# A change to a kernel

A Trainium2 kernel in raw Bass. Each change is traced through the code before it is run; then its result is given, and at the end why.

## The inputs

From the reference program:

~~~python
kernel_name = 'mk_flamingo_gated_d4_seqx_r8_6d53f1'
~~~

The reference program's inputs, by name, type and shape:

~~~text
x: float32 [16, 256, 128]
ctx_1024: float32 [16, 64, 128]
mask_Bx1xSxS2_ik1: int32 [16, 1, 256, 64]
g_xattn: float32 [4]
g_ffn: float32 [4]
L0_xattn_WQ: float32 [16, 128, 64]
L0_xattn_WK: float32 [16, 128, 64]
L0_xattn_WV: float32 [16, 128, 64]
L0_xattn_WO: float32 [1024, 128]
L0_ffn_weight: float32 [128, 128]
L0_ffn_bias: float32 [128]
L0_ffn_delta_w: float32 [128, 4]
L0_ffn_delta_act: float32 [1]
L1_xattn_Wv: float32 [8, 8]
L1_xattn_Wk: float32 [8, 8]
L1_xattn_Wq: float32 [8, 8]
L1_ffn_proj: float32 [128, 16]
L1_ffn_C1: float32 [16, 64]
L1_ffn_Win1: float32 [129, 64]
L1_ffn_Wout1: float32 [512, 64]
L1_ffn_C2: float32 [16, 64]
L1_ffn_Win2: float32 [513, 64]
L1_ffn_Wout2: float32 [128, 64]
L2_xattn_w_sim: float32 [384]
L2_xattn_b_sim: float32 [1]
L2_xattn_W_qv: float32 [512, 128]
L2_xattn_b_qv: float32 [128]
L2_ffn_input_ids: int32 [2, 64]
L2_ffn_gate_w: float32 [16, 128]
L2_ffn_gate_b: float32 [16]
L2_ffn_w13: float32 [16, 128, 128]
L2_ffn_w2: float32 [16, 128, 64]
L2_ffn_w13_s: float32 [128, 128]
L2_ffn_w2_s: float32 [128, 64]
L3_xattn_Wq: float32 [128, 128]
L3_xattn_bq: float32 [128]
L3_xattn_Wk: float32 [128, 128]
L3_xattn_bk: float32 [128]
L3_xattn_Wv: float32 [128, 128]
L3_xattn_bv: float32 [128]
L3_xattn_Wp: float32 [128, 128]
L3_xattn_bp: float32 [128]
L3_ffn_Wg: float32 [128, 8]
L3_ffn_W_in: float32 [8, 128, 512]
L3_ffn_W_out: float32 [8, 256, 128]
~~~

## The kernel

This version passes the check below. Parts that the changes do not touch are left out, as marked.

~~~python
import concourse.bass as bass
from concourse import mybir
from contextlib import ExitStack
class Steps:
    def __init__(self, eng, sem):
        self.eng, self.sem, self.n, self.base = eng, sem, 0, 0
    def __call__(self, ins):
        ins.then_inc(self.sem, 1)
        self.n += 1
        self.eng.wait_ge(self.sem, self.base + self.n)
    def loop(self, start, end, per, body):
        before = self.n
# ... lines 13 to 17 left out
def flamingo_stack(nc, A, out):
    f32, bf16, i32, u32 = mybir.dt.float32, mybir.dt.bfloat16, mybir.dt.int32, mybir.dt.uint32
    ALU, ACT, AX = mybir.AluOpType, mybir.ActivationFunctionType, mybir.AxisListType
    MUL, ADD, SUB, MAX, MIN = ALU.mult, ALU.add, ALU.subtract, ALU.max, ALU.min
    ds = bass.ds
    B, S, D, T = 16, 256, 128, 64
    NT = B * S // 128
    H, HD = 16, D // 16
    TPG = 4
    NG = NT // TPG
    BPG = TPG * 128 // S
    GW = TPG * 128
    HT = H * T
# ... lines 31 to 38 left out
    with ctx:
# ... lines 40 to 48 left out
        mean, rstd = sb("mean", [128, NT]), sb("rstd", [128, NT])
        lnt = sb("lnt", [128, 4, NT])
        ctxT = sb("ctxT", [128, B * T])
        big_a, big_b = sb("big_a", [128, B * HT]), sb("big_b", [128, B * HT])
        att = sb("att", [128, 4 * HT])
        probs = att[:, 0:2 * HT].rearrange("p (j n) -> p j n", j=2)
        probsT = att[:, 2 * HT:4 * HT].rearrange("p (j n) -> p j n", j=2)
        vals = sb("vals", [128, 8, 128])
        xn = sb("xn", [128, 2, TPG, D])
        xnT = sb("xnT", [128, 2, GW])
# ... lines 59 to 64 left out
        ident = sb("ident", [128, 128])
# ... lines 66 to 71 left out
        msplit, msplitT = sb("msplit", [128, 2, 128], bf16), sb("msplitT", [128, S], bf16)
# ... lines 73 to 85 left out
        wq0, wq0T = sb("wq0", [128, D]), sb("wq0T", [128, D])
# ... lines 87 to 89 left out
        psum = ctx.enter_context(nc.psum_tensor("bank", [128, 8 * 512], f32))
        bank = [psum[:, 512 * i:512 * (i + 1)] for i in range(8)]
# ... lines 92 to 99 left out
        g_built, stats_ready = sem("g_built"), sem("stats_ready")
        biased, masked = sem("biased"), sem("masked")
        layer_done = sem("layer_done")
# ... lines 103 to 125 left out
        att_sems, narrow = Att(), Narrow()
        front_sems = Front()
        q_done, q_xT, q_xT_evac, q_o, q_o_read = sem("q_done"), sem("q_xT"), sem("q_xT_evac"), sem("q_o"), sem("q_o_read")
        SHIFTED, HALVED, EARLY = 3, 6, 7
        def turned_to(g, half=1):
            return 2 * g + half + 1 if g < HALVED else HALVED + g + 1
        def readied(g):
            return SHIFTED + g
# ... lines 134 to 173 left out
        def scratch(store, at, parts, *shape):
            n = 1
            for k in shape:
                n *= k
            v = store[0:parts, at:at + n]
            names = " ".join("abcd"[:len(shape)])
            return v.rearrange(f"p ({names}) -> p {names}", **dict(zip("abcd", shape))) if len(shape) > 1 else v
# ... lines 181 to 202 left out
        u2, g2, rb = scratch(big_a, 12288, 128, NG, D), scratch(big_a, 14336, 128, B * T), scratch(big_a, 6144, 96, B * T)
        rb3, w2x = big_a[0:96, 15360:15360 + B * T // 2].bitcast(bf16), scratch(big_a, 15872, 128, 3, 32)
# ... lines 205 to 245 left out
        notmask = big_a[:, B * S:B * S * 3 // 2].bitcast(bf16).rearrange("p (b s) -> p b s", b=B)
        pT = att[:, 0:2 * HT].rearrange("p (i c s) -> p i c s", i=4, c=2)
        qT = vals[:, 4:8, :].rearrange("p (n a) d -> p n (a d)", n=2)
        SETTLED, FIRST_NORMED, FIRST_SIMILAR = NT - TPG, 3 * TPG, 5 * TPG
# ... lines 250 to 255 stand in the diff
        small = scratch(big_a, 4096, 128, 8, NT)
        a4, aT = scratch(big_a, 4352, 128, TPG, 128), scratch(big_a, 4864, 48, GW)
        g1s, g2s, z1s, z2s = (scratch(big_a, 5376 + 512 * k, 128, GW) for k in range(4))
        estats = scratch(big_a, 7424, 128, NT, 6)
# ... lines 260 to 265 left out
        g1, g3 = (store[:, 0:B * HT // 2].rearrange("p (b n) -> p b n", b=B) for store in (big_b, big_a))
        @block.sync
        def _(sp):
            for dst, src in ((wkT, "wkT0"), (wqT, "wqT0")):
                sp.dma_start(dst, A[src]).then_inc(dma_wqk, 16)
            for dst, src in ((wvT, "wvT0"), (wo, "wo0")):
                sp.dma_start(dst, A[src]).then_inc(dma_wvo, 16)
            sp.dma_start(ctxT[:, :], A["ctxT"]).then_inc(dma_ctx, 16)
            sp.dma_start(x[:, 0:TPG, :], A["x"][:, 0:TPG, :]).then_inc(dma_x_first, 16)
            for dst, src in ((head_of, "head_of"), (tg, "gates"), (ident, "ident"), (identb, "identb"), (tri, "tri"),
                             (onesb, "onesb")):
                sp.dma_start(dst[:, :], A[src]).then_inc(dma_const, 16)
# ... lines 278 to 345 left out
        def _(pe):
# ... lines 347 to 369 left out
            def layer1_key(n):
# ... lines 371 to 374 left out
                src = ctxT[:, n * 512:(n + 1) * 512] if n < 2 else keys_mid[n % 2]
# ... lines 376 to 380 left out
            def half_transposes(g, half):
                pe.wait_ge(q_done, 2 * g + 2)
                for j in range(2):
                    mm = nc.tensor.transpose(bank[6][:, j * 128:(j + 1) * 128], xn[:, 1, 2 * half + j], ident[:, :])
                mm.then_inc(q_xT, 1)
            def half_products(g, half):
                pe.wait_ge(q_xT_evac, turned_to(g, half))
                if g or half:
                    pe.wait_ge(q_o_read, turned_to(g, half) - 1)
                for j in range(2):
                    at = (2 * half + j) * 128
                    mm = nc.tensor.matmul(bank[7][:, (1 + j) * 128:(2 + j) * 128], xnT[:, 1, at:at + 128], wq0T[:, :],
                                          start=True, stop=True)
                mm.then_inc(q_o, 1)
            def attention0(s, G):
# ... lines 396 to 423 left out
                def shift(b):
# ... lines 425 to 430 left out
                def values(b):
                    for r in (1, 0):
                        if b and r == 0:
                            pe.wait_ge(s.o_read, 2 * b)
                        for par in range(2):
                            mm = nc.tensor.matmul(bank[4 + r][64 * par:64 * par + 64, :], ctxT[:, b * T:(b + 1) * T],
                                                  wvo[:, par, 4 * r:4 * r + 4], start=True, stop=True)
                        mm.then_inc(s.v, 1)
# ... lines 439 to 475 left out
                for b in range(B):
# ... lines 477 to 485 left out
                    pe.wait_ge(s.normed, 2 * b + 1)
# ... lines 487 to 490 left out
                    if b > 4:
# ... lines 492 to 497 stand in the diff
                    chunk_transposes(1, 0)
# ... lines 499 to 505 left out
                    if b + 1 < B:
# ... lines 507 to 513 stand in the diff
                def to_features(b):
                    pe.wait_ge(s.xn, t0 + b + 1)
                    if b and not wide:
                        pe.wait_ge(s.xT_evac, t0 + b)
# ... lines 518 to 520 left out
                        pe.wait_ge(s.p_read, b - 3)
                    if b == 2 and wide:
# ... lines 523 to 529 stand in the diff
                    dst = bank[7][:, S:2 * S] if b < 2 else bank[6][:, 0:S]
                    nc.tensor.matmul(dst, wblk[:, 1], xnT[:, b % 2, 0:S], start=True, stop=True).then_inc(s.q, 1)
                def natural(b, j):
                    pe.wait_ge(s.q_evac if wide else s.xT_evac, b + 1)
                    if b or j:
                        pe.wait_ge(s.free, 2 * t0 + 2 * b + j)
                    if b and j == 0 and wide:
                        pe.wait_ge(s.nmT_evac, t0 + b)
# ... lines 538 to 549 left out
                def turned(b):
                    if b:
# ... lines 552 to 558 stand in the diff
                            nc.tensor.matmul(bank[i][:, c * S:(c + 1) * S], G[rows_i, b, at:at + 128], feat(b)[rows_i, :],
                                             start=c == 0, stop=False, skip_group_check=True)
# ... lines 561 to 566 left out
                def maxima_transposes(b):
                    pe.wait_ge(s.split, t0 + b + 1)
                    if not wide:
                        pe.wait_ge(s.xT_evac, min(b + 2, B))
                    nmT = (bank[4][:, 0:128] if wide else bank[6][:, S:S + 128]).bitcast(bf16)
                    for j in range(2):
                        mm = nc.tensor.transpose(nmT[:, j * 128:(j + 1) * 128], msplit[:, j], identb[:, :])
                    mm.then_inc(s.nmT, 1)
                def shift(b):
                    pe.wait_ge(s.nmT_evac, t0 + b + 1)
                    for c in range(2):
                        for i in range(4):
                            rows_i = slice(32 * i, 32 * i + 8)
                            mm = nc.tensor.matmul(bank[i][:, c * S:(c + 1) * S], sel[rows_i, c * 128:(c + 1) * 128],
                                                  msplitT[rows_i, :], start=False, stop=True, skip_group_check=True)
                    mm.then_inc(s.shifted, 1)
                def values(b):
                    if wide:
# ... lines 585 to 590 stand in the diff
                    for a in range(2):
                        mm = nc.tensor.matmul(bank[5 if wide else 0][64 * a:64 * a + 64, 0:128], ctxT[:, b * T:(b + 1) * T], wblk[:, 2],
                                              start=True, stop=True)
                    mm.then_inc(s.v, 1)
                def weighted(b):
# ... lines 596 to 601 stand in the diff
                            mm = nc.tensor.matmul(bank[7][32 * i:32 * i + 32, c * S:(c + 1) * S], vz[:, b % 2, 2 * i + c],
                                                  pT[:, i, c], start=True, stop=True)
# ... lines 604 to 642 left out
                        ranks((b - 2) // 2, bank[6][:, 400:472])
                    projection(b)
# ... lines 645 to 659 stand in the diff
                        if b + 2 < B:
                            to_features(b + 2)
                        if b + 1 < B:
                            values(b + 1)
# ... lines 664 to 672 left out
                def layer3():
                    last = NC2 * NG - LAG
# ... lines 675 to 714 left out
                    ranks(NB3 - 1, bank[3][:, 0:72])
# ... lines 716 to 730 stand in the diff
                                     start=k == 0, stop=False)
                nc.tensor.matmul(dst.rearrange("p (a k d) -> p a k d", a=1, k=4), ones[:, :],
# ... lines 733 to 752 stand in the diff
                    for k in range(2):
                        mm = nc.tensor.matmul(bank[4 + k], notmask[halves[k], 0, 0:128], negI[halves[k], :],
                                              start=False, stop=True)
# ... lines 756 to 781 stand in the diff
                    for j in range(TPG):
                        mm = nc.tensor.transpose(bank[0][:, j * 128:(j + 1) * 128], a4[:, j], ident[:, :])
                    mm.then_inc(r_aT, 1)
                def features(g):
                    if g in (0, 1, 2):
                        pe.wait_ge(front_sems.xn, g + 1)
                    else:
                        pe.wait_ge(r_xn, g - 2)
                    if g > 1:
                        pe.wait_ge(front_sems.xT_evac, g - 1)
# ... lines 792 to 794 left out
                    mm.then_inc(front_sems.xT, 1)
                def logits(g):
                    pe.wait_ge(front_sems.xT_evac, g + 1)
# ... lines 798 to 986 left out
            def warm_array(n, at):
                for _ in range(n):
                    nc.tensor.matmul(bank[at][:, :], identb[:, :], negI[:, :], start=True, stop=True)
# ... lines 990 to 1006 left out
                    pe.wait_ge(front_sems.xn, F2S["xn"] + g + 1)
# ... lines 1008 to 1015 left out
                    pe.wait_ge(front_sems.xT_evac, F2S["xT_evac"] + g + 1)
# ... lines 1017 to 1067 left out
            def experts3():
                chunks = CHUNKS3
                def features(q):
# ... lines 1071 to 1076 left out
                    mm.then_inc(m.xT, 1)
                def up(q):
                    ex, i, n = chunks[q]
                    pe.wait_ge(m.xT_evac, T3 + q + 1)
# ... lines 1081 to 1090 left out
                def down(q):
                    ex, i, n = chunks[q]
                    pe.wait_ge(e.act, e3["act"] + 2 * q + 2)
                    if q:
                        pe.wait_ge(e.o_read, e3["o_read"] + q)
# ... lines 1096 to 1106 left out
                    up(q)
                    down(q - 1)
# ... lines 1109 to 1118 stand in the diff
            mumoe(features_s, similarities)
            pe.wait_ge(dma_w[1], 4 * 16)
            pe.wait_ge(dma_blk, 32)
            down2 = experts2(similarity_turns)
            pe.wait_ge(g_built, 2 * B)
# ... lines 1124 to 1129 left out
        def _(act):
            def fold_weights():
                for n in range(0, 8, 2):
                    act.wait_ge(kernel0_mm, n + 1)
                    act.wait_ge(kernel0_evac, n)
                    src = bank[n][:, :]
                    if n < 4:
                        nc.scalar.copy(wqkT[:, 4 * n:4 * n + 4], src.rearrange("p (h d) -> p h d", h=4)).then_inc(kernel0_evac, 1)
# ... lines 1138 to 1156 left out
            def ffn_norms(g):
                act.wait_ge(att_sems.ready, readied(g))
                if g > 1:
                    act.wait_ge(q_done, 2 * g - 2)
                for j in range(TPG):
                    t = TPG * g + j
                    ins = nc.scalar.activation(unrounded[:, g % 2, j], x[:, t], ACT.Identity, bias=lnt[:, 2, t:t + 1],
                                               scale=rstd[:, t:t + 1])
                ins.then_inc(q_normed, 1)
# ... lines 1166 to 1175 left out
            def attention0(s):
# ... lines 1177 to 1186 left out
                def feature_evac(b):
                    act.wait_ge(s.xT, b + 1)
                    nc.scalar.copy(xnT[:, 0, 0:S], bank[6][:, 0:S]).then_inc(s.xT_evac, 1)
# ... lines 1190 to 1192 left out
                def maxima_evac(b):
                    act.wait_ge(s.nmT, b + 1)
                    nc.scalar.copy(msplitT[:, 0:128], bank[6][:, S:S + 64].bitcast(bf16)).then_inc(s.nmT_evac, 1)
# ... lines 1196 to 1229 left out
                for b in range(B):
# ... lines 1231 to 1246 left out
                    turned_evac(b, 0)
# ... lines 1248 to 1253 stand in the diff
                    turned_evac(b, 3)
            def narrow_attention(L, s, scale):
                wide, t0 = L == 3, 0 if L == 1 else B
                def feature_evac(b):
                    act.wait_ge(s.xT, t0 + b + 1)
                    nc.scalar.copy(xnT[:, (b if wide else b + 1) % 2, 0:S],
                                   bank[7 if wide and b < 2 else 6][:, 0:S]).then_inc(s.xT_evac, 1)
                def query_evac(b):
                    act.wait_ge(s.q, b + 1)
                    nc.scalar.activation(qT[:, b % 2], bank[7][:, S:2 * S] if b < 2 else bank[6][:, 0:S], ACT.Identity,
                                         bias=colb[:, COL_BQ:COL_BQ + 1]).then_inc(s.q_evac, 1)
                def maxima_evac(b):
                    act.wait_ge(s.nmT, t0 + b + 1)
                    nmT = bank[4][:, 0:128] if wide else bank[6][:, S:S + 128]
                    nc.scalar.copy(msplitT[:, :], nmT.bitcast(bf16)).then_inc(s.nmT_evac, 1)
# ... lines 1269 to 1273 left out
                def output_evac(b):
                    act.wait_ge(s.o, t0 + b + 1)
                    nc.scalar.copy(oF.rearrange("p c s -> p (c s)"), bank[7]).then_inc(s.o_evac, 1)
# ... lines 1277 to 1291 stand in the diff
                    if b + 2 < B:
                        feature_evac(b + 2)
# ... lines 1294 to 1303 left out
                    nc.scalar.activation(pr, pr, ACT.Exp).then_inc(k3.softmax, 1)
# ... lines 1305 to 1328 stand in the diff
                    nc.scalar.copy(aT, bank[0][0:48, :]).then_inc(r_aT_evac, 1)
                def rank_gates(g, k):
                    act.wait_ge(r_g, g + 1)
                    nc.scalar.copy((g1s, g2s)[k], bank[1 + k][:, :]).then_inc(r_g_evac, 1)
                def feature_evac(g):
                    act.wait_ge(front_sems.xT, g + 1)
                    nc.scalar.copy(xnT_all[:, g * GW:(g + 1) * GW], bank[4 + g % 2 if g < NG - 1 else 7][:, :]) \
                        .then_inc(front_sems.xT_evac, 1)
# ... lines 1337 to 1418 left out
                    act.wait_ge(front_sems.xT, F2S["xT"] + g + 1)
# ... lines 1420 to 1488 left out
            def ln_roots(n):
                nc.scalar.activation(warm[:, n:n + 1], ones[0:1, 0:1], ACT.Sqrt)
                act.wait_ge(ln_var, n - 1)
                nc.scalar.activation(rstd[:, :], lnt[:, 3], ACT.Sqrt).then_inc(ln_root, 1)
# ... lines 1493 to 1495 left out
            attention0(att_sems)
            quantised_ffn()
            narrow_attention(1, narrow, D ** -0.5)
            act.wait_ge(layer_done, 3)
# ... lines 1500 to 1506 left out
        def _(pool):
            step = Steps(pool, pool_step)
            def spread_keys(G):
                with pool.Fori(0, B) as b:
                    nc.gpsimd.tensor_tensor(G[:, ds(b, 1), :].rearrange("p a (h t) -> p (a h) t", h=H // 2),
                                            khat[:, ds(b * T, T)].unsqueeze(1).broadcast_to([128, H // 2, T]),
                                            head8[:, :].unsqueeze(2).broadcast_to([128, H // 2, T]), MUL).then_inc(g_built, 1)
            def attention_norms(n, s):
# ... lines 1515 to 1524 stand in the diff
                    if 2 * b == SETTLED:
# ... lines 1526 to 1529 left out
                    ins.then_inc(s.xn, 1)
                    if n == 2:
                        pool.wait_ge(s.xn, t0 + b + 1)
# ... lines 1533 to 1539 left out
            def similarity_keys():
                step(nc.gpsimd.memset(w2x, 0.0))
                nc.gpsimd.tensor_copy(w2x[:, :, 0:1], colb[:, COL_W2:COL_W2 + 1].unsqueeze(1).broadcast_to([128, 3, 1])) \
# ... lines 1543 to 1554 stand in the diff
                step(tt(spread, ve, vo, ADD))
                step(ts(spread, spread, 1.0 / D, LN_EPS, MUL, ADD))
                step(tt(square, apart, apart, MUL))
                step(ts(square, square, 0.25, None, MUL))
                step(tt(v, spread, square, ADD))
                step(ts(r.bitcast(i32), v.bitcast(i32), -0.5, float(0x5f3759df), MUL, ADD))
                for _ in range(3):
                    step(tt(apart, r, r, MUL))
# ... lines 1563 to 1570 stand in the diff
                nc.gpsimd.tensor_tensor(blocks, blocks, qsc[:, g % 2, 2, :].unsqueeze(2).broadcast_to([128, 16, 32]),
                                        MUL).then_inc(q_done, 1)
# ... lines 1573 to 1580 left out
            def attention0(s):
                for b in range(B):
                    if b > 1 and b % 2 == 0:
                        statistics0(b // 2 - 1)
                    if b == 3:
# ... lines 1586 to 1592 stand in the diff
                        unscaled((b - 3) // 2)
# ... lines 1594 to 1604 stand in the diff
                step(nc.gpsimd.memset(a4, 0.0))
                step(nc.gpsimd.memset(scan0, 1.0))
                nc.gpsimd.memset(scan0[:, :, 0:1], 0.0).then_inc(pool_set, 1)
                pool.wait_ge(stats_ready, 3)
                def norms(g):
                    pool.wait_ge(front_sems.xT, g - 1)
# ... lines 1611 to 1666 left out
                        pool.wait_ge(front_sems.xT, F2S["xT"] + g - 1)
# ... lines 1668 to 1738 left out
        def _(dve):
            step = Steps(dve, dve_step)
            tensor_scalar, tensor_tensor, stt = (nc.vector.tensor_scalar, nc.vector.tensor_tensor,
# ... lines 1742 to 1744 left out
            def fold_weights():
                for n in range(1, 8, 2):
                    dve.wait_ge(kernel0_mm, n + 1)
                    dve.wait_ge(kernel0_evac, n)
                    src = bank[n][:, :]
# ... lines 1750 to 1775 left out
            def moments_of(tiles):
                me, ve, mo, vo = (part(stats[:, :, k], tiles) for k in (1, 2, 4, 5))
                step(tensor_tensor(part(lnt[:, 0], tiles), me, mo, SUB))
                step(tensor_tensor(part(mean, tiles), me, mo, ADD))
                step(tensor_scalar(part(mean, tiles), part(mean, tiles), 0.5, None, MUL))
                step(tensor_tensor(part(lnt[:, 1], tiles), ve, vo, ADD))
                step(stt(part(lnt[:, 2], tiles), part(lnt[:, 0], tiles), 0.25, part(lnt[:, 0], tiles), MUL, MUL))
            def first_root(tiles):
                v, r = part(lnt[:, 3], tiles), part(rstd, tiles)
                step(stt(v, part(lnt[:, 1], tiles), 1.0 / D, part(lnt[:, 2], tiles), MUL, ADD))
                step(tensor_scalar(v, v, LN_EPS, None, ADD))
                step(tensor_scalar(r.bitcast(i32), v.bitcast(i32), -0.5, float(0x5f3759df), MUL, ADD))
            def better_root(tiles):
                v, r, w = part(lnt[:, 3], tiles), part(rstd, tiles), part(lnt[:, 0], tiles)
                step(tensor_tensor(w, r, r, MUL))
                step(stt(w, w, -0.5, v, MUL, MUL))
                step(stt(r, w, 1.5, r, ADD, MUL))
            def norm(dst, t):
                return tensor_scalar(dst, x[:, t], mean[:, ds(t, 1)], rstd[:, ds(t, 1)], SUB, MUL)
            def residual(n, t, o, out_read, count, tiles=1, statistics=True):
                view = x[:, ds(t, tiles), :]
                gate = tg[:, n // 2 + 4 * (n % 2):n // 2 + 4 * (n % 2) + 1]
                stt(view, o.rearrange("p (j d) -> p j d", d=D), gate, view, MUL, ADD).then_inc(out_read, 1)
                dve.wait_ge(out_read, count)
                if statistics:
                    token_statistics(t, tiles)
# ... lines 1802 to 1805 left out
            def block_scales(g):
                dve.wait_ge(q_normed, g + 1)
                amax, scale, inv = (qsc[:, g % 2, k, :] for k in range(3))
                step(nc.vector.tensor_reduce(amax, unrounded[:, g % 2].rearrange("p j (n k) -> p (j n) k", k=32), AX.X, MAX,
                                             apply_absolute_value=True))
                step(tensor_scalar(amax, amax, 1e-30, None, MAX))
                step(tensor_scalar(amax.bitcast(i32), amax.bitcast(i32), 0x7F800000, None, ALU.bitwise_and))
                step(tensor_scalar(scale, amax, 0.25, deltas[:, 4:5], MUL, MUL))
                nc.vector.reciprocal(inv, scale).then_inc(q_rounded, 1)
            def rounded(g):
                src, dst = unrounded[:, g % 2].rearrange("p j d -> p (j d)"), xn[:, 1].rearrange("p j d -> p (j d)")
# ... lines 1817 to 1824 left out
            def half_output(g, half):
                if not half:
                    dve.wait_ge(biased, g + 1)
                dve.wait_ge(q_o, turned_to(g, half))
                residual(1, TPG * g + 2 * half, bank[7][:, 128:384], q_o_read, turned_to(g, half), tiles=2)
# ... lines 1830 to 1862 left out
            def attention0(s):
                def maxima(b):
                    for j in range(2):
                        dve.wait_ge(s.scores, 2 * b + j + 1)
                        ins = nc.vector.tensor_reduce(nmax[:, j], psum[:, 1024 * j:1024 * (j + 1)].rearrange(
                            "p (h t) -> p h t", t=T), AX.X, MAX, negate=True)
                    step(ins)
                def split(b):
                    both = nmax.rearrange("p j (h k) -> p (j h) k", k=8)
                    parts = msplit[:, 0].rearrange("p (n e) -> p n e", e=32)
                    step(nc.vector.tensor_copy(parts[:, :, 0:8], both))
                    tensor_tensor(parts[:, :, 8:16], both, parts[:, :, 0:8], SUB).then_inc(s.nmax, 1)
# ... lines 1875 to 1914 left out
            def narrow_attention(L, s, last_output):
# ... lines 1916 to 1918 left out
                def maxima(b, j):
                    dve.wait_ge(s.nat, 2 * t0 + 2 * b + j + 1)
                    nc.vector.tensor_reduce(nmax[:, j], psum[:, 2048:3072].rearrange("p (h t) -> p h t", t=T),
                                            AX.X, MAX, negate=True).then_inc(s.free, 1)
                def split(b):
                    dve.wait_ge(s.free, 2 * t0 + 2 * b + 2)
                    both = nmax.rearrange("p j (i h) -> p (j i) h", h=4)
                    parts = msplit.rearrange("p j (i e) -> p (j i) e", e=32)
                    step(nc.vector.tensor_copy(parts[:, :, 0:4], both))
                    tensor_tensor(parts[:, :, 4:8], both, parts[:, :, 0:4], SUB).then_inc(s.split, 1)
                def values(b):
# ... lines 1930 to 1943 left out
                def output(b):
                    dve.wait_ge(s.oT, t0 + b + 1)
                    o = bank[7].rearrange("p (k e) -> p k e", e=32)[:, :, 0:18].rearrange("p k (a e) -> p k a e", a=2)
                    sums = rsum.rearrange("p j h -> p (j h)")[:, 0:32].rearrange("p (k a) -> p k a", a=2)
                    step(nc.vector.reciprocal(sums, o[:, :, :, HD]))
                    tensor_tensor(y.rearrange("p j (k a d) -> p (j k) a d", a=2, d=HD), o[:, :, :, 0:HD],
                                  sums.unsqueeze(3).broadcast_to([128, 16, 2, HD]), MUL).then_inc(s.y, 1)
# ... lines 1951 to 1996 left out
                def slots(i):
# ... lines 1998 to 2009 left out
                    step(tensor_scalar(slots3[:, :, tiles], packed[:, :, 0:n], float(NOWHERE), None, ADD))
# ... lines 2011 to 2023 stand in the diff
                            first_root(middle)
                            for _ in range(3):
                                better_root(middle)
                            nc.vector.drain().then_inc(stats_ready, 1)
                        if b == 2:
                            dve.wait_ge(layer_done, 2)
# ... lines 2030 to 2035 left out
                        if b == 4:
                            better_root(rest)
                            better_root(rest)
                            nc.vector.drain().then_inc(stats_ready, 1)
# ... lines 2040 to 2049 left out
                def layer3():
# ... lines 2051 to 2056 left out
                    for b in range(B):
# ... lines 2058 to 2075 left out
                        if b == 0:
                            token_statistics(SETTLED, TPG)
                            nc.vector.drain().then_inc(layer_done, 1)
# ... lines 2079 to 2081 left out
                        if b == 2:
# ... lines 2083 to 2085 left out
                            nc.vector.drain().then_inc(stats_ready, 1)
# ... lines 2087 to 2107 left out
                else:
                    layer1()
            def quantised_ffn():
                def output(g):
# ... lines 2112 to 2134 stand in the diff
                    self.count = q + 1
# ... lines 2136 to 2164 left out
                def deltas(self):
                    o, tt, flat = self, tensor_tensor, lambda v: v.rearrange("p t e -> p (t e)")
# ... lines 2167 to 2177 left out
                def thresholds(self):
                    o, sm, reduce, tt = self, self.small, nc.vector.tensor_reduce, tensor_tensor
# ... lines 2180 to 2187 left out
            def mumoe():
# ... lines 2189 to 2202 left out
                def output(g):
                    dve.wait_ge(r_o, g + 1)
                    residual(3, TPG * g, bank[7][:, :], r_o_read, g + 1, tiles=TPG)
# ... lines 2206 to 2255 left out
            def similarity_attention(last_output):
# ... lines 2257 to 2291 left out
                def output(g):
                    dve.wait_ge(m.o, g + 1)
                    tiles = x[:, TPG * g:TPG * g + TPG].rearrange("p (k j) d -> p k j d", k=2)
                    o = psum[:, 2048:3072].rearrange("p (k j d) -> p k j d", k=2, d=D)[:, :, 0:2]
                    stt(tiles, o, tg[:, 2:3], tiles, MUL, ADD).then_inc(m.o_read, 1)
                    dve.wait_ge(m.o_read, g + 1)
# ... lines 2298 to 2348 left out
            def experts2(last_output):
# ... lines 2350 to 2389 left out
                def output(g):
                    dve.wait_ge(e.down, NC2 * (g + 1))
                    residual(5, TPG * g, bank[6][:, :], e.o_read, g + 1, tiles=TPG, statistics=False)
# ... lines 2393 to 2474 left out
            def experts3():
# ... lines 2476 to 2498 left out
                def evacuated(q):
                    ex, i, n = chunks[q]
                    dve.wait_ge(e.o, e3["o"] + q + 1)
                    nc.vector.tensor_copy(xs[:, ex, i:i + n, 0:D], bank[7][:, 0:n * 128].rearrange("p (j d) -> p j d", d=D)
                                          ).then_inc(e.o_read, 1)
# ... lines 2504 to 2524 left out
                                  ).then_inc(k3.added, 1)
# ... lines 2526 to 2532 stand in the diff
            dve.wait_ge(layer_done, 3)
            ln_statistics(2)
            nc.vector.drain().then_inc(stats_ready, 1)
# ... lines 2536 to 2598 left out
~~~

## The check

Each version is built for the chip and then run in the instruction-level simulator with its race detector on. The run must end, and the outputs must be finite and agree with the reference within bounds. A version can fail by a data race, a semaphore race, a deadlock, NaN or inf, wrong values, a read of memory that it has not written, or a refusal by the build. The simulator fills memory that was never written with NaN and refuses most reads of bytes that still belong to an earlier tile. The race detector takes semaphore waits and drains, with what follows from them, as order. Queue order serves between TensorE's matmuls and transposes, except in the row-tile case below; on another engine it does not order a compute instruction's write after an earlier compute instruction's read, whatever the distance. It also counts as data races, when nothing orders them, two engines on one PSUM bank and 32-partition quadrant, reads included; two matmuls from different row tiles of one tiling mode into one bank and quadrant; and two Pool instructions in which different Q7 cores both read or both write the same 16 partitions, the cores being counted from each operand's start partition. A wait on an engine's compute instruction covers its earlier compute instructions. Most reads of SBUF or PSUM bytes last written under another tensor's name are refused, padding included.

## Change 1, to the kernel above

~~~diff
--- before.py
+++ after.py
@@ -250,6 +250,7 @@
         oF = att[:, 2 * HT:2 * HT + 512].rearrange("p (c s) -> p c s", c=2)
         vz = vals[:, 0:4, :].rearrange("p a d -> p (a d)").rearrange("p (n k e) -> p n k e", n=2, k=8)
         unrounded = scratch(big_b, 8192, 128, 2, TPG, D)
+        tokens0 = scratch(att, 3072, 128, GW)
         keys_mid = (xnT[:, 1], xn[:, 1].rearrange("p j d -> p (j d)"))
         KEY_BANKS = tuple(range(8)) + (6, 0, 1, 2, 3, 7, 4, 5) + tuple((7, 4, 5)[n % 3] for n in range(H + 4))
         zs, dz, ztmp, s1, s2, et1, et2, scan0 = (scratch(big_a, 512 * k, 128, NT, E1) for k in range(8))
@@ -492,6 +493,11 @@
                         half_products(*divmod(b - 5, 2))
                     if b + 2 < B:
                         to_features(b + 2)
+                    if b == B - 1:
+                        pe.wait_ge(narrow.xn, 1)
+                        for j in range(2):
+                            mm = nc.tensor.transpose(bank[6][:, j * 128:(j + 1) * 128], xn[:, 0, j], ident[:, :])
+                        mm.then_inc(narrow.xT, 1)
                     pe.wait_ge(s.pT_evac, 4 * b + 1)
                     weighted(0, 0)
                     pe.wait_ge(s.normed, 2 * b + 2)
@@ -507,7 +513,7 @@
                         shift(b + 1)
                     pe.wait_ge(s.pT_evac, 4 * b + 4)
                     weighted(1, 1).then_inc(s.o, 1)
-            def narrow_attention(L, s, G, down2=None):
+            def narrow_attention(L, s, G, down2=None, ffn=None):
                 wide, t0 = L == 3, 0 if L == 1 else B
                 def feat(b):
                     return qT[:, b % 2] if wide else xnT[:, (b + 1) % 2, 0:S]
@@ -523,7 +529,8 @@
                         pe.wait_ge(e.o_read, NG)
                     dst = bank[7 if wide and b < 2 else 6]
                     for j in range(2):
-                        mm = nc.tensor.transpose(dst[:, j * 128:(j + 1) * 128], xn[:, b % 2, j], ident[:, :])
+                        src = y[:, j] if b == 1 and not wide else xn[:, b % 2, j]
+                        mm = nc.tensor.transpose(dst[:, j * 128:(j + 1) * 128], src, ident[:, :])
                     mm.then_inc(s.xT, 1)
                 def queries(b):
                     pe.wait_ge(s.xT_evac, t0 + b + 1)
@@ -552,7 +559,6 @@
                         pe.wait_ge(s.exp, 2 * t0 + 2 * b)
                     if not wide:
                         pe.wait_ge(s.v_evac, b + 1)
-                        pe.wait_ge(q_o_read, turned_to(NG - 1))
                     for c in range(2):
                         for i in range(4):
                             rows_i, at = slice(32 * i, 32 * i + 32), 256 * (i % 2) + 128 * c
@@ -585,6 +591,8 @@
                         pe.wait_ge(s.free, 2 * t0 + 2 * b + 2)
                     elif b:
                         pe.wait_ge(s.exp, 2 * b - 1)
+                    else:
+                        pe.wait_ge(m.u_evac, 2)
                     for j in range(2 if wide else 0):
                         nc.tensor.matmul(bank[5][:, 128 + j * NE3:128 + (j + 1) * NE3], xnT[:, b % 2, j * 128:(j + 1) * 128],
                                          wg3, start=True, stop=True)
@@ -596,6 +604,8 @@
                     pe.wait_ge(s.v_evac, t0 + b + 1)
                     if b:
                         pe.wait_ge(s.y, t0 + b)
+                    elif not wide:
+                        pe.wait_ge(q_o_read, turned_to(NG - 1))
                     pe.wait_ge(s.exp, 2 * t0 + 2 * b + 2)
                     for c in range(2):
                         for i in range(4):
@@ -645,15 +655,21 @@
                 def projected_last():
                     pe.wait_ge(s.yT_evac, B)
                     projection(B - 1)
-                def layer1():
+                def layer1(transposes, products):
                     to_features(1)
+                    natural(0, 1)
+                    transposes(NG - 2)
+                    products(NG - 2)
                     values(0)
-                    natural(0, 1)
                     turned(0)
                     for b in range(B):
                         maxima_transposes(b)
+                        if b == 0:
+                            transposes(NG - 1)
                         if b + 1 < B:
                             natural(b + 1, 0)
+                        if b == 0:
+                            products(NG - 1)
                         shift(b)
                         if b:
                             output_tokens(b - 1)
@@ -716,15 +732,15 @@
                 if wide:
                     layer3()
                 else:
-                    layer1()
+                    layer1(*ffn)
             def similarity_row():
                 pe.wait_ge(dma_w[0], len(early) * 16)
                 pe.wait_ge(m.g2, 1)
                 for n in range(2):
-                    nc.tensor.matmul(bank[3 + n][0:96, :], w2x.rearrange("p k e -> p (k e)"), ctxT[:, n * 512:(n + 1) * 512],
+                    nc.tensor.matmul(bank[2 + n][0:96, :], w2x.rearrange("p k e -> p (k e)"), ctxT[:, n * 512:(n + 1) * 512],
                                      start=True, stop=True).then_inc(m.rb, 1)
             def similarity_values(n):
-                dst = bank[5 + n]
+                dst = bank[n]
                 for k in range(4):
                     g = 4 * n + k
                     nc.tensor.matmul(dst[:, k * 128:(k + 1) * 128], ctxT[:, 2 * g * T:2 * (g + 1) * T], wqv[:, 1],
@@ -733,20 +749,10 @@
                                  rows[:, ROW_QV:ROW_QV + 1, :].unsqueeze(2).broadcast_to([1, 1, 4, D]),
                                  start=False, stop=True).then_inc(m.u, 1)
             def quantised_ffn():
-                half_transposes(HALVED - 1, 1)
-                similarity_row()
-                half_products(HALVED - 1, 1)
-                similarity_values(0)
-                similarity_values(1)
-                def attention_features():
-                    pe.wait_ge(narrow.xn, 1)
-                    for j in range(2):
-                        mm = nc.tensor.transpose(bank[6][:, j * 128:(j + 1) * 128], xn[:, 0, j], ident[:, :])
-                    mm.then_inc(narrow.xT, 1)
                 def attention_scores():
-                    pe.wait_ge(narrow.xT_evac, 1)
                     pe.wait_ge(g_built, B)
                     pe.wait_ge(masked, 8)
+                    pe.wait_ge(att_sems.o_read, 2 * B)
                     halves = [slice(64 * k, 64 * k + 64) for k in range(2)]
                     for k in range(2):
                         nc.tensor.matmul(bank[4 + k], xnT[halves[k], 1, 0:128], g1[halves[k], 0, :], start=True, stop=False)
@@ -756,26 +762,25 @@
                     mm.then_inc(narrow.nat, 1)
                 def transposes(g):
                     pe.wait_ge(q_done, 2 * g + 2)
+                    pe.wait_ge(q_o_read, turned_to(g) - 1)
                     for j in range(TPG):
-                        mm = nc.tensor.transpose(bank[0][:, j * 128:(j + 1) * 128], xn[:, 1, j], ident[:, :])
+                        mm = nc.tensor.transpose(bank[7][:, j * 128:(j + 1) * 128], xn[:, 1, j], ident[:, :])
                     mm.then_inc(q_xT, 1)
                 def products(g):
                     pe.wait_ge(q_xT_evac, turned_to(g))
-                    if g > HALVED:
-                        pe.wait_ge(q_o_read, turned_to(g) - 1)
                     for j in range(TPG):
-                        mm = nc.tensor.matmul(bank[1][:, j * 128:(j + 1) * 128], xnT[:, 0, j * 128:(j + 1) * 128], wq0T[:, :],
+                        mm = nc.tensor.matmul(bank[7][:, j * 128:(j + 1) * 128], tokens0[:, j * 128:(j + 1) * 128], wq0T[:, :],
                                               start=True, stop=True)
                     mm.then_inc(q_o, 1)
-                transposes(NG - 2)
-                pe.wait_ge(m.u_evac, 2)
-                attention_features()
-                products(NG - 2)
+                pe.wait_ge(narrow.xT_evac, 1)
+                half_transposes(HALVED - 1, 1)
                 attention_scores()
-                pe.wait_ge(q_o_read, turned_to(HALVED - 1))
-                warm_array(7, 3)
-                transposes(NG - 1)
-                products(NG - 1)
+                similarity_row()
+                half_products(HALVED - 1, 1)
+                similarity_values(0)
+                similarity_values(1)
+                warm_array(3, 2)
+                return transposes, products
             def mumoe(features_s, similarities):
                 def gate_transposes(g):
                     pe.wait_ge(r_a4, g + 1)
@@ -1109,10 +1114,8 @@
                 down(len(chunks) - 1)
             fold_layer0()
             attention0(att_sems, g0)
-            pe.wait_ge(layer_done, 1)
-            quantised_ffn()
-            pe.wait_ge(g_built, B)
-            narrow_attention(1, narrow, g1)
+            ffn0 = quantised_ffn()
+            narrow_attention(1, narrow, g1, ffn=ffn0)
             warm_array(24, 0)
             pe.wait_ge(layer_done, 3)
             features_s, similarities, similarity_turns = similarity_steps()
@@ -1248,6 +1251,9 @@
                     turned_evac(b, 1)
                     if b + 2 < B:
                         feature_evac(b + 2)
+                    if b == B - 1:
+                        act.wait_ge(narrow.xT, 1)
+                        nc.scalar.copy(xnT[:, 1, 0:S], bank[6][:, 0:S]).then_inc(narrow.xT_evac, 1)
                     turned_evac(b, 2)
                     if b + 1 < B:
                         maxima_evac(b + 1)
@@ -1277,15 +1283,13 @@
                 def turned_evac(b):
                     act.wait_ge(s.yT, b + 1)
                     nc.scalar.copy(xnT[:, 1, S:2 * S], bank[6][:, S:2 * S]).then_inc(s.yT_evac, 1)
-                for b in range(2):
-                    if b or wide:
-                        feature_evac(b)
+                for b in range(2 if wide else 0):
+                    feature_evac(b)
                     if b == 0:
                         nc.scalar.activation(warm[:, 1:2], ones[0:1, 0:1], ACT.Exp)
-                    if wide:
-                        query_evac(b)
-                maxima_evac(0)
+                    query_evac(b)
                 if wide:
+                    maxima_evac(0)
                     act.wait_ge(e.down, NC2 * NG)
                 for b in range(B):
                     exponentials(b)
@@ -1305,24 +1309,26 @@
             def similarity_row():
                 for n in range(2):
                     act.wait_ge(m.rb, n + 1)
-                    nc.scalar.activation(rb[:, n * 512:(n + 1) * 512], bank[3 + n][0:96, :], ACT.Identity,
+                    nc.scalar.activation(rb[:, n * 512:(n + 1) * 512], bank[2 + n][0:96, :], ACT.Identity,
                                          bias=colb[0:96, COL_BSIM:COL_BSIM + 1]).then_inc(m.rb_evac, 1)
             def similarity_values(n):
                 act.wait_ge(m.u, n + 1)
-                nc.scalar.copy(u2[:, 4 * n:4 * n + 4], bank[5 + n][:, :].rearrange("p (g d) -> p g d", g=4)) \
+                nc.scalar.copy(u2[:, 4 * n:4 * n + 4], bank[n][:, :].rearrange("p (g d) -> p g d", g=4)) \
                     .then_inc(m.u_evac, 1)
             def quantised_ffn():
                 half_evac(HALVED - 1, 1)
                 similarity_row()
+                ffn_norms(NG - 1)
                 similarity_values(0)
                 similarity_values(1)
-                ffn_norms(NG - 1)
+                act.wait_ge(narrow.xT, 2)
+                nc.scalar.copy(xnT[:, 0, 0:S], bank[6][:, 0:S]).then_inc(narrow.xT_evac, 1)
                 act.wait_ge(q_xT, turned_to(NG - 2))
-                nc.scalar.copy(xnT[:, 0], bank[0][:, :]).then_inc(q_xT_evac, 1)
-                act.wait_ge(narrow.xT, 1)
-                nc.scalar.copy(xnT[:, 1, 0:S], bank[6][:, 0:S]).then_inc(narrow.xT_evac, 1)
+                nc.scalar.copy(tokens0, bank[7][:, :]).then_inc(q_xT_evac, 1)
+                act.wait_ge(narrow.nmT, 1)
+                nc.scalar.copy(msplitT[:, :], bank[6][:, S:S + 128].bitcast(bf16)).then_inc(narrow.nmT_evac, 1)
                 act.wait_ge(q_xT, turned_to(NG - 1))
-                nc.scalar.copy(xnT[:, 0], bank[0][:, :]).then_inc(q_xT_evac, 1)
+                nc.scalar.copy(tokens0, bank[7][:, :]).then_inc(q_xT_evac, 1)
             def mumoe(first_similar):
                 def gate_evac(g):
                     act.wait_ge(r_aT, g + 1)
@@ -1515,10 +1521,10 @@
                 t0 = (n - 1) * B
                 if n == 2:
                     pool.wait_ge(stats_ready, 8)
-                for b in range(1 if n == 1 else 0, B):
+                for b in range(2 if n == 1 else 0, B):
                     if b > 1:
                         pool.wait_ge(s.xT, t0 + b - 1)
-                    elif n == 1:
+                    if n == 1 and b == 3:
                         pool.wait_ge(q_xT, turned_to(NG - 1))
                     if n == 1 and 2 * b == 2 * TPG:
                         pool.wait_ge(stats_ready, 1)
@@ -1543,12 +1549,10 @@
                     .then_inc(m.g2, 1)
                 nc.gpsimd.tensor_scalar(g2, ctxT[:, :], colb[:, COL_W3:COL_W3 + 1], colb[:, COL_W1:COL_W1 + 1],
                                         MUL, ADD).then_inc(m.g2, 1)
-            def statistics0(g):
-                tiles = slice(TPG * g, TPG * g + TPG)
+            def moments_and_roots(tiles):
                 me, ve, mo, vo = (stats[:, tiles, k] for k in (1, 2, 4, 5))
                 apart, spread, square, v = (lnt[:, k, tiles] for k in range(4))
                 mu, r, tt, ts = mean[:, tiles], rstd[:, tiles], nc.gpsimd.tensor_tensor, nc.gpsimd.tensor_scalar
-                pool.wait_ge(att_sems.normed, 4 * g + 5)
                 step(tt(apart, me, mo, SUB))
                 step(tt(mu, me, mo, ADD))
                 step(ts(mu, mu, 0.5, None, MUL))
@@ -1563,8 +1567,18 @@
                     step(tt(apart, apart, v, MUL))
                     step(ts(apart, apart, -0.5, 1.5, MUL, ADD))
                     step(tt(r, r, apart, MUL))
-                step(tt(square, mu, r, MUL))
-                ts(square, square, -1.0, None, MUL).then_inc(att_sems.ready, 1)
+            def statistics0(g):
+                tiles = slice(TPG * g, TPG * g + TPG)
+                shift = lnt[:, 2, tiles]
+                pool.wait_ge(att_sems.normed, 4 * g + 5)
+                moments_and_roots(tiles)
+                step(nc.gpsimd.tensor_tensor(shift, mean[:, tiles], rstd[:, tiles], MUL))
+                nc.gpsimd.tensor_scalar(shift, shift, -1.0, None, MUL).then_inc(att_sems.ready, 1)
+            def norms1(b, dst):
+                for j in range(2):
+                    t = 2 * b + j
+                    ins = nc.gpsimd.tensor_scalar(dst[:, j], x[:, t], mean[:, t:t + 1], rstd[:, t:t + 1], SUB, MUL)
+                ins.then_inc(narrow.xn, 1)
             def unscaled(g):
                 pool.wait_ge(q_rounded, 2 * g + 1)
                 blocks = unrounded[:, g % 2].rearrange("p j (n k) -> p (j n) k", k=32)
@@ -1586,7 +1600,11 @@
                         pool.wait_ge(dma_w[0], len(early) * 16)
                         pool.wait_ge(tables_done, 1)
                         step(nc.gpsimd.tensor_scalar(bias0, bias0, tg[:, 4:5], None, MUL))
+                    if b == B - 3:
+                        moments_and_roots(slice(0, 2 * TPG))
                     if b == B - 1:
+                        pool.wait_ge(s.xT, B)
+                        norms1(0, xn[:, 0])
                         pool.wait_ge(s.scores, 2 * B)
                         similarity_keys()
                     if b > 2 and b % 2:
@@ -1594,11 +1612,8 @@
                     if b > 3 and b % 2 == 0:
                         rescaled(b // 2 - 2)
             def quantised_ffn():
+                norms1(1, y)
                 rescaled(NG - 2)
-                pool.wait_ge(att_sems.ready, readied(NG - 1))
-                for j in range(2):
-                    ins = nc.gpsimd.tensor_scalar(xn[:, 0, j], x[:, j], mean[:, j:j + 1], rstd[:, j:j + 1], SUB, MUL)
-                ins.then_inc(narrow.xn, 1)
                 unscaled(NG - 1)
                 rescaled(NG - 1)
             def mumoe():
@@ -2011,13 +2026,11 @@
                     nc.vector.drain().then_inc(k3.slots, 1)
                 def layer1():
                     middle, rest = slice(2 * TPG, SETTLED), slice(SETTLED, NT)
-                    maxima(0, 0)
-                    last_output(NG - 1)
+                    last_output(maxima, split, values)
                     nc.vector.drain().then_inc(layer_done, 1)
-                    values(0)
-                    maxima(0, 1)
                     for b in range(B):
-                        split(b)
+                        if b:
+                            split(b)
                         if b == 0:
                             moments_of(middle)
                         if b == 1:
@@ -2112,23 +2125,29 @@
                     dve.wait_ge(biased, g + 1)
                     dve.wait_ge(q_o, turned_to(g))
                     residual(1, TPG * g, bank[1][:, :], q_o_read, turned_to(g), tiles=TPG)
-                ends, last = None, slice(NT - 2 * TPG, NT)
-                step(nc.vector.drain())
-                moments_of(ends)
-                first_root(ends)
-                for _ in range(3):
-                    better_root(ends)
-                stt(lnt[:, 2, last], mean[:, last], -1.0, rstd[:, last], MUL, MUL).then_inc(att_sems.ready, 1)
-                rounded(NG - 2)
-                half_output(HALVED - 1, 1)
-                block_scales(NG - 1)
-                step(nc.vector.memset(vals[:, 0:4, :], 0.0))
-                for a in range(2):
-                    ins = nc.vector.memset(vz[64 * a:64 * a + 64, :, :, 9 * a + HD:9 * a + HD + 1], 1.0)
-                step(ins)
-                rounded(NG - 1)
-                output(NG - 2)
-                return output
+                def first_scores(maxima, split, values):
+                    last = slice(SETTLED, NT)
+                    step(nc.vector.drain())
+                    moments_of(last)
+                    first_root(last)
+                    for _ in range(3):
+                        better_root(last)
+                    stt(lnt[:, 2, last], mean[:, last], -1.0, rstd[:, last], MUL, MUL).then_inc(att_sems.ready, 1)
+                    maxima(0, 0)
+                    rounded(NG - 2)
+                    half_output(HALVED - 1, 1)
+                    block_scales(NG - 1)
+                    step(nc.vector.memset(vals[:, 0:4, :], 0.0))
+                    for a in range(2):
+                        ins = nc.vector.memset(vz[64 * a:64 * a + 64, :, :, 9 * a + HD:9 * a + HD + 1], 1.0)
+                    step(ins)
+                    maxima(0, 1)
+                    rounded(NG - 1)
+                    split(0)
+                    values(0)
+                    output(NG - 2)
+                    output(NG - 1)
+                return first_scores
             class Entmax:
                 def __init__(self, q):
                     tiles = slice(q * NT // 4, (q + 1) * NT // 4)
@@ -2526,7 +2545,6 @@
             fold_weights()
             attention0(att_sems)
             nc.vector.drain().then_inc(layer_done, 1)
-            dve.wait_ge(layer_done, 1)
             output0 = quantised_ffn()
             narrow_attention(1, narrow, output0)
             nc.vector.drain().then_inc(layer_done, 1)
~~~

### Trace

**Step 1. The hunks in order.**
- `tokens0` names att columns 3072..3583.
- PE attention0, b=15: transposes `xn[:, 0]` into bank 6 and raises `narrow.xT`.
- `narrow_attention` gains `ffn`; `to_features(1)` reads `y`.
- `turned` loses `pe.wait_ge(q_o_read, ...)`; narrow `values(0)` gains `m.u_evac` 2; `weighted(0)` gains `q_o_read`.
- PE `layer1` interleaves `transposes`/`products` for tile groups 6 and 7.
- `similarity_row` moves from banks 3, 4 to 2, 3; `similarity_values` from 5, 6 to 0, 1.
- PE `quantised_ffn` is reordered; transposes and products of groups 6 and 7 go to bank 7; `warm_array(3, 2)` replaces `warm_array(7, 3)`.
- The PE `layer_done` 1 wait and the second `g_built` wait go.
- ACT evacuates the first features in attention0 and reorders the rest, with `tokens0` as destination.
- Pool: `moments_and_roots`, `norms1`, and changed norm loop bounds.
- DVE: `first_scores` takes over the opening of layer 1.

**Step 2. Constants.** B=16, NT=32, TPG=4, NG=8, HALVED=6. `turned_to(5,1)` = 12, `turned_to(6)` = 13, `turned_to(7)` = 14. `readied(7)` = 10. att is 4096 wide; `pT` takes 0..2047 and `oF` 2048..2559, so `tokens0` overlaps neither. It lies in layer 0's `probsT`. ACT writes it only after `q_xT` 13, which PE raises after `attention_scores` waited for `att_sems.o_read` 32. The old PE readers are finished by then.

**Step 3. Can the new queues lock up?** PE needs `narrow.xn` 1 at b=15. Pool's `norms1(0, xn[:, 0])` waits for `s.xT` 16, which `to_features(15)` raises at b=13. ACT then copies and raises `xT_evac` 1. PE goes on to `half_transposes(5,1)`, which needs `q_done` 12; Pool's `rescaled(5)` runs at b=14. `attention_scores` raises `nat` 1, and DVE `maxima(0,0)` raises `free` 1 for `natural(0,1)`. `to_features(1)` needs `xn` 2, from `norms1(1, y)`. `transposes(6)` needs `q_done` 14 and `q_o_read` 12; `half_output(5,1)` gives the 12. `products(6)` needs `q_xT_evac` 13, from the ACT copy.

For group 7, `transposes(7)` needs `q_o_read` 13 from DVE `output(6)`, which waits for `q_o` 13 only. `maxima_transposes(0)` needs `split` 1, and `split(0)` precedes `output(6)` on DVE. `rounded(7)` also comes earlier. No cycle appears in the printed lines.

**Step 4. Which bank holds the FFN products?** PE now writes:
`mm = nc.tensor.matmul(bank[7][:, j * 128:(j + 1) * 128], tokens0[...], wq0T[:, :], ...)`
and raises `q_o`. The consumer is a context line of the DVE hunk:
`residual(1, TPG * g, bank[1][:, :], q_o_read, turned_to(g), tiles=TPG)`.
Does anything copy bank 7 to bank 1? The printed steps contain no such copy. The last printed writer of bank 1 before `turned(0)` is `similarity_values(1)`, `dst = bank[n]`. Thus `output(6)` adds `u2` data or layer-1 scores to x, gated, instead of the FFN output. The values are wrong in themselves.

**Step 5. Is that bank 1 read ordered with layer 1's scores?** `turned(0)` writes `bank[i][:, c * S:(c + 1) * S]` for i=0..3. Its printed waits are `s.v_evac` 1 and, for later b, others. The `q_o_read` wait was deleted. DVE order is `values(0)`, which raises `v_evac`, then `output(6)`. DVE `output(6)` waits for `q_o` 13, raised before PE's `turned(0)`, and `biased`. PE's `turned(0)` waits for the DVE instruction before `output(6)`. Neither covers the other: the read and the score matmuls are unordered on bank 1, all quadrants. PE's next wait for `output(6)` is in `transposes(7)`, after `turned(0)`. The Trainium skill's PSUM page says any two engines on one bank and quadrant at once collide, with no arbitration.

`output(7)` has the same trouble: `q_o` 14 is raised before `shift(0)`, which writes banks 0..3 and waits only for `nmT_evac` 1 from ACT. ACT's exponentials of these banks likewise have no printed tie to `q_o_read` 14. The new wait in `weighted(0)` comes after all of them.

**Step 6. The warm-up matmuls.** `similarity_row` writes bank 2 (n=0) and 3 (n=1). ACT reads with `nc.scalar.activation(rb[...], bank[2 + n][0:96, :], ...)` and raises `m.rb_evac`. PE follows with `half_products(5,1)`, the two `similarity_values`, then `warm_array(3, 2)`, which writes all of bank 2. What orders the ACT read before that? `half_products` waits for `q_xT_evac` 12, raised by `half_evac`, the ACT call before `similarity_row`; and for `q_o_read` 11, raised by the previous half. The `similarity_values` body has no `rb_evac` wait. The earlier code had `pe.wait_ge(m.u_evac, 2)` before its warm-up, which covered the `rb` reads in ACT order; now that wait sits in `values(0)`, later in the PE queue. So `warm_array(3, 2)` writes bank 2 with ACT's read of `bank[2][0:96]` unordered. This is a second race, met before step 5.

**Step 7. The remaining places.** `similarity_values` writes banks 0 and 1, and `values(0)` waits for `m.u_evac` 2 before reusing bank 0, which closes that reuse. Bank 7 reuse in `transposes(6)` is covered by `q_o_read` 12; its products overwrite the transposes only after `q_xT_evac` 13. The `narrow.xT` counts seen by ACT are 1 then 2, in PE order. Bank 6 gets the second features only after `xT_evac` 1. The maxima copy `bank[6][:, S:S + 128]` waits for `nmT` 1. The `y` write by Pool against layer 0's last accesses of `y` depends on lines left out.

**Step 8. Weighing.** No printed wait leads to a deadlock, and the new operands are legal fp32 SBUF and PSUM uses. Two unordered PSUM bank pairs hold on every schedule by the semaphore relation: bank 2 between `warm_array(3, 2)` and ACT's `rb` read, then bank 1 between `turned(0)` and `output(6)`. Wrong values from reading bank 1 would show only in the comparison at the end. The race detector should stop the run first, with a data race on a PSUM bank.

Verdict before the run: it fails with a data race (chance of passing: 3 in 100).

### Result

The version failed with a data race.

~~~text
PsumBankConflict: PSUM bank conflict (core 0): PE WRITE(bank) and the earlier Activation READ(bank) both use PSUM bank 2, partitions 0-31, and nothing orders them: the earlier instruction is Activation instruction #320 and engine PE is only synchronized with Activation instructions through #319.
Prior Instruction I-6255 : ACT Activation wait:S[m_rb]>=1 out=[dt.float32@big_a_set+6144:[[16384, 96], [1, 512]]] in=[dt.float32@bank_set+1024:[[4096, 96], [1, 512]], dt.float32@colb_set+7:[[8, 96], [1, 1]], 1, 0] func=ActivationFunctionType.Identity  update:S[m_rb_evac]++1
Current Instruction I-1597 :  PE Matmult out=[dt.float32@bank_set+1024:[[4096, 128], [1, 512]]] in=[dt.bfloat16@negI_set:[[512, 128], [1, 512]], dt.bfloat16@identb_set:[[128, 128], [1, 128]]] start_tensor_calc=True stop_tensor_calc=True tile_size=(128, 128) tile_position=(0, 0) 
~~~

## Trying a fix

Step 6 found it: Activation #320, I-6255, is the n=0 `rb` read of bank 2, and I-1597 is the first matmul of `warm_array(3, 2)`. PE needs `m.rb_evac`. Steps 4 and 5 require `output(g)` to read bank 7 rather than bank 1.

~~~diff
--- before.py
+++ after.py
@@ -780,4 +780,5 @@
                 similarity_values(0)
                 similarity_values(1)
+                pe.wait_ge(m.rb_evac, 2)
                 warm_array(3, 2)
                 return transposes, products
@@ -2125,5 +2126,5 @@
                     dve.wait_ge(biased, g + 1)
                     dve.wait_ge(q_o, turned_to(g))
-                    residual(1, TPG * g, bank[1][:, :], q_o_read, turned_to(g), tiles=TPG)
+                    residual(1, TPG * g, bank[7][:, :], q_o_read, turned_to(g), tiles=TPG)
                 def first_scores(maxima, split, values):
                     last = slice(SETTLED, NT)
~~~

Both `rb` copies need only work that PE has already issued, so the wait for 2 cannot lock up and orders the reads before the warm-up. Bank 7 is reused by `transposes(7)` after `q_o_read` 13 and by `weighted(0)` after 14, so the corrected read stays ordered and sees the products. The remaining risk is the reuse of `y`, `xn` and other storage in left-out lines, which the first stop may have hidden. Chance of passing: 77 in 100.

The patched version passed the check.

The run confirms both hunks together; the patched version was not run on a chip, and the bank 7 hunk was not tested alone. The patch cures the fault and keeps the change whole. Bank 2 needs only count 1 of `m.rb_evac`; count 2 adds the wait for the bank 3 read, which the warm-up does not touch.

## Why change 1 failed

The deciding rule is the Trainium skill's PSUM page, which the race detector applies: two engines on one bank and quadrant must be ordered. Before the change, the warm-up used bank 3, also read by ACT for `rb`, but `pe.wait_ge(m.u_evac, 2)` stood ahead of it and covered those reads.

For the second fault the rule is plain dataflow: `output(g)` has to read the bank into which the products raising `q_o` were written.

The page says colliding reads return mostly wrong data and the run ends with status 1004. On hardware the values in `rb` could be wrong if ACT falls behind PE; this was not run.

The trace in hindsight. Step 6 decided it: the right bank, reader and lost wait. The message names that bank and reader and shows that no wait of PE covers the read; the lost wait itself is read from the diff. Step 3 is false in "waits for `q_o` 13 only": `output(6)` also waits for `biased` 7, as step 5 itself allows. Step 5 rests on left-out lines for the body of `values(0)` and for what raises `biased`, so its bank 1 race is likely but was not seen; the checker stopped earlier. Step 4 follows from printed code, and the patched version removes that fault by reading `bank[7]`. Its pass also shows, in the simulator, that the order in step 3 does not deadlock and that step 7's open doubt about `y` is no fault there.

To carry over. When a change moves a wait on another engine or sends matmuls to another PSUM bank, find the earlier reads and writes by other engines in that bank and the quadrants written, and check that waits, direct or through another engine, still order them before the first write. When products change bank, check that their reader's bank changes too.
